# A change to a kernel

A Trainium2 kernel in raw Bass. Each change is traced through the code before it is run; then its result is given, and at the end why.

## The inputs

From the reference program:

~~~python
kernel_name = 'mk_seq_postln_d2_jaxref_r8_f0d519'
~~~

The reference program's inputs, by name, type and shape:

~~~text
L0_attn_x: float32 [4, 1024, 128]
L0_attn_in_proj_w: float32 [772, 128]
L0_attn_conv_w: float32 [512, 4]
L0_attn_conv_b: float32 [512]
L0_attn_dt_bias: float32 [4]
L0_attn_A_log: float32 [4]
L0_attn_D: float32 [4]
L0_attn_norm_w: float32 [256]
L0_attn_out_proj_w: float32 [128, 256]
L0_attn_gate_w: float32 [512, 128]
L0_attn_up_w: float32 [512, 128]
L0_attn_down_w: float32 [128, 512]
L0_attn_mixer_scale: float32 [128]
L0_attn_mlp_scale: float32 [128]
L0_ffn_W: float32 [8, 128, 128]
L0_ffn_b: float32 [8, 128]
L0_ffn_Wg: float32 [8, 128]
L0_ffn_bg: float32 [8]
L1_attn_ln_g: float32 [128]
L1_attn_ln_b: float32 [128]
L1_attn_w_qkv: float32 [128, 384]
L1_attn_b_qkv: float32 [384]
L1_attn_w_rel: float32 [8, 16]
L1_attn_w_out: float32 [128, 128]
L1_attn_b_out: float32 [128]
L1_ffn_w_gate: float32 [128, 8]
L1_ffn_c_fc: float32 [8, 128, 384]
L1_ffn_c_proj: float32 [8, 192, 128]
~~~

## The kernel

This version passes the check below. Parts that the changes do not touch are left out, as marked.

~~~python
from contextlib import ExitStack
import numpy as np
import concourse.bass as bass
from concourse import mybir
F32 = mybir.dt.float32
BF16 = mybir.dt.bfloat16
I32 = mybir.dt.int32
U32 = mybir.dt.uint32
ALU = mybir.AluOpType
ACT = mybir.ActivationFunctionType
AX = mybir.AxisListType
P = 128
# ... lines 13 to 15 left out
NT = L // P
HALF = L // 2
HT = NT // 2
D_INNER = 256
NSTATE = 128
SSM_HEADS = 4
SSM_DIM = D_INNER // SSM_HEADS
TAPS = 4
CONV_TILES = (D_INNER + 2 * NSTATE) // P
# ... lines 25 to 29 left out
HD = D // HEADS
QUAD = 4
# ... lines 32 to 37 left out
OWN_ROWS = len(PARTS) * HD
# ... lines 39 to 41 left out
VSTEP = HD + 1
# ... lines 43 to 57 left out
PROJECTED = [(0, n) for n in range(6)] + [(1, n) for n in range(6)]
CONVOLVED = [i for i, (H, n) in enumerate(PROJECTED) if n < CONV_TILES]
N_PROJ = len(PROJECTED)
N_CONV = len(CONVOLVED)
# ... lines 62 to 71 left out
TURN_NO = {kind_b: i for i, kind_b in enumerate(TURNS)}
# ... lines 73 to 82 left out
def build(nc, t):
    with ExitStack() as ctx:
        def sb(name, shape, dt=F32):
            return ctx.enter_context(nc.sbuf_tensor(name, shape, dt))
# ... lines 87 to 96 left out
        ident = sb("ident", [P, P])
        ident16 = sb("ident16", [P, P], BF16)
        ones = sb("ones", [P, P])
        ones16 = sb("ones16", [P, P], BF16)
        upto = sb("upto", [P, P])
        after = sb("after", [P, P])
# ... lines 103 to 106 left out
        w_in = sb("w_in", [P, 2 * D_INNER + 2 * NSTATE + SSM_HEADS])
        conv_w = sb("conv_w", [P, CONV_TILES, TAPS])
        conv_b = sb("conv_b", [P, CONV_TILES])
        dt_bias = sb("dt_bias", [P, SSM_HEADS])
        a_neg = sb("a_neg", [P, SSM_HEADS])
# ... lines 112 to 127 left out
        w_qkv = sb("w_qkv", [P, 3 * D])
        b_q = sb("b_q", [P, 1])
        b_k = sb("b_k", [P, 1])
        b_v = sb("b_v", [P, D])
        w_proj = sb("w_proj", [P, D])
        b_proj = sb("b_proj", [P, D])
        rel_own = sb("rel_own", [P, 1])
        rel_other = sb("rel_other", [P, 1])
        M_COLS, T_COLS = 16396, 14136
        space = sb("space", [P, M_COLS + T_COLS])
        M, T = space[:, 0:M_COLS], space[:, M_COLS:M_COLS + T_COLS]
        raw = M[:, 0:4108].rearrange("p (f n) -> p f n", f=CONV_TILES)
# ... lines 140 to 149 stand in the diff
        AQ = M[0:SCORE_ROWS + SHIFT_PARTS, 0:8192].bitcast(BF16).rearrange("p (h n) -> p h n", h=HEADS)
        BK = M[0:SCORE_ROWS + SHIFT_PARTS, 8192:16384].bitcast(BF16).rearrange("p (h n) -> p h n", h=HEADS)
        hidT = T[:, 0:4096].rearrange("p (f n) -> p f n", f=HID_TILES)
        junk = T[:, 0:1024].rearrange("p (t d) -> p t d", t=NT)
        x1n = T[:, 2048:3072].rearrange("p (t d) -> p t d", t=NT)
        silu_g = T[:, 4096:5120].rearrange("p (s n) -> p s n", s=2)
        g3T = T[0:3 * E, 5120:5632].bitcast(BF16)
        gT = T[0:E, 5632:6656]
        xs = T[:, 6656:8704].rearrange("p (s n) -> p s n", s=XS_SLOTS)
        qrest = T[:, 5632:6656]
        qf = T[:, 6656:7680]
        kf = T[:, 7680:8704]
# ... lines 162 to 190 left out
        mix_sq = sb("mix_sq", [P, NT])
        rstd_mix = sb("rstd_mix", [P, NT])
        ss = sb("ss", [P, NT])
        rstd3 = sb("rstd3", [P, NT])
        o_rec = sb("o_rec", [P, HT, QUAD])
        smax = sb("smax", [P, 2, 16])
        shift16 = sb("shift16", [P, SHIFT_PARTS, 16], BF16)
        shiftT = sb("shiftT", [SHIFT_PARTS * 16, P], BF16)
        dtz = sb("dtz", [P, NT, SSM_HEADS])
        dtu = sb("dtu", [P, NT, SSM_HEADS])
        dts = sb("dts", [P, NT, SSM_HEADS])
        dts2 = sb("dts2", [P, NT, SSM_HEADS])
# ... lines 203 to 209 stand in the diff
        hst = sb("hst", [P, 2, SSM_HEADS, SSM_DIM])
        hdec = sb("hdec", [P, SSM_HEADS, SSM_DIM])
        lg = sb("lg", [P, NT, E])
        sc = sb("sc", [P, NT, E])
        red = sb("red", [P, NT])
        top8 = sb("top8", [P, NT, 8])
        idx8 = sb("idx8", [P, NT, 8], U32)
        idxf = sb("idxf", [P, NT, 8])
        pick = sb("pick", [P, TOPK, NT, E])
        pw = sb("pw", [P, TOPK, NT, E])
        gsel = sb("gsel", [P, NT, E])
        grest = sb("grest", [P, NT, E])
# ... lines 222 to 236 left out
        def carve(cols):
            place[0] += cols
            assert place[0] <= M_COLS
            return M[:, place[0] - cols:place[0]]
# ... lines 241 to 247 left out
        place[0] = 0
        res = carve(B * NT * TOPK * D).rearrange("p (b t d) -> p b t d", b=B, t=NT)
        fin = carve(B * NT * D).rearrange("p (b t d) -> p b t d", b=B, t=NT)
        fin_mv = carve(4 * NT).rearrange("p (s t k) -> p s t k", s=2, t=NT)
        fin_var = carve(2 * NT).rearrange("p (s t) -> p s t", s=2)
        fin_rstd = carve(2 * NT).rearrange("p (s t) -> p s t", s=2)
        fin_shift = carve(2 * NT).rearrange("p (s t) -> p s t", s=2)
        ex_ids = sb("ex_ids", [P, 2, CAP_TILES], U32)
        ps = ctx.enter_context(nc.psum_tensor("ps", [P, 8, HALF], F32))
        def sem(name):
            return ctx.enter_context(nc.semaphore(name))
        S = type("Stages", (), {n: sem(n) for n in """
# ... lines 260 to 267 stand in the diff
            qk_psum v_psum q_ready k_ready q_part k_part q_rest k_rest v_ready rows_stored v_stored dve_step
            pos_back rows_back0 rows_back1 rows_back2 rows_back3 v_back0 v_back1
            s_psum s_max shift_hi shift_cut shiftT_psum shiftT_sb shift_stored shift_back
            st_psum p_ready pv_done pv_evac pvT_psum o_recip o_ready tbank_free
            oT_psum oT_sb proj_out res_bias x3_kept pick16_ready rank_psum slot_ready row_ids scattered rows_out
            """.split()})
        x_loaded = [sem(f"x_loaded{s}") for s in range(2)]
        v_back = S.v_back0, S.v_back1
        rows_back = S.rows_back0, S.rows_back1, S.rows_back2, S.rows_back3
        ex_loaded = [sem(f"ex_loaded{s}") for s in range(EX_SLOTS)]
        ex_tr, ex_xT_ready, ex_up, ex_silu_ready, ex_hid_ready, ex_down, ex_out_ready, ex_ids_ready, all_scattered = (
            sem(n) for n in "ex_tr ex_xT_ready ex_up ex_silu_ready ex_hid_ready ex_down ex_out_ready ex_ids_ready "
# ... lines 280 to 298 left out
        def bank(i):
            return ps[:, i, :]
        def tiles4(i):
            return ps[:, i, :].rearrange("p (t d) -> p t d", t=HT)
        def per_tile(ap):
            return ap.unsqueeze(2).to_broadcast([P, ap.shape[1], D])
# ... lines 305 to 311 left out
        TRB, STUB, SEGB, YB, OUTB = 0, 1, 2, 3, 4
        SB, STB, PVB, TB = 0, 4, 6, 7
        MIX_BANK = OUTB, YB
        def proj_bank(i):
            return OUTB if i % 2 == 0 else YB
# ... lines 317 to 330 left out
        ] + [(d_col[SSM_DIM * (h % 2):SSM_DIM * (h % 2 + 1), h // 2:h // 2 + 1], row(t["D"][h:h + 1], SSM_DIM))
             for h in range(SSM_HEADS)] + [
# ... lines 333 to 344 left out
        LAST_MAMBA = max(s for s, (m, p, q) in enumerate(SLOTS) if m is not None)
        @block.sync
        def _(sp):
# ... lines 348 to 362 left out
            sp.dma_start(expert_in.rearrange("(p c) d -> p c d", p=P),
                         blank[:].unsqueeze(1).to_broadcast([P, E * CAPACITY // P, ROW])).then_inc(S.zero_filled, 16)
# ... lines 365 to 367 left out
            def store_rows(b):
                for s in range(3):
                    sp.wait_ge(S.q_part, 3 * b + s + 1)
                    for n, (qp, kp) in enumerate(PARTS):
# ... lines 372 to 375 left out
                    for n, (qp, kp) in enumerate(PARTS):
# ... lines 377 to 386 left out
            def position_rows():
                sp.wait_ge(S.pos_stored, 2 * 16)
                for n, (qp, kp) in enumerate(PARTS):
                    lo = OWN_ROWS + HD * n
                    sp.dma_start(AQ[lo:lo + HD, :, :], pos_q_parts[qp].unsqueeze(1)
                                 .to_broadcast([HD, HEADS, L])).then_inc(S.pos_back, 16)
                    sp.dma_start(BK[lo:lo + HD, :, :], pos_k_parts[kp]).then_inc(S.pos_back, 16)
                sp.dma_start(BK[SCORE_ROWS:SCORE_ROWS + SHIFT_PARTS].rearrange("p h (r n) -> p (h r) n", n=P),
                             ones16[0:SHIFT_PARTS].unsqueeze(1).to_broadcast([SHIFT_PARTS, HEADS * NT, P])).then_inc(S.pos_back, 16)
            def values_of(b):
                sp.dma_start(v_now[:, b % 2].rearrange("p t n -> p (t n)"), v_rows[b]).then_inc(v_back[b % 2], 16)
            for s, (m, p, q) in enumerate(SLOTS):
# ... lines 399 to 401 left out
                if s == LAST_MAMBA + 1:
                    sp.wait_ge(S.x1_ready, 2 * B)
# ... lines 404 to 458 left out
        def _(pe):
            def transposes(src, dst, done, n=HT):
                for i in range(n):
                    last = nc.tensor.transpose(tile(dst, i), src(i), ident[:])
                last.then_inc(done, 1)
            def tile(a, n):
                return a[:, n * P:(n + 1) * P]
            def mm(out, lhsT, rhs, first=True, last=True):
                return nc.tensor.matmul(out, lhsT, rhs, start=first, stop=last)
            def turned(kind, b):
                return 2 * TURN_NO[kind, b]
            def input_turned(b):
                pe.wait_ge(S.in_norm, 2 * b + 2)
                if b >= 1:
                    pe.wait_ge(S.xdt_ready, NT * b)
                    pe.wait_ge(S.gm_ready, NT * b)
                    pe.wait_ge(S.btok_ready, NT * b)
                    pe.wait_ge(S.h_ready, NT * b)
                    pe.wait_ge(S.mix_var, 2 * b)
                for H, to in enumerate((TRB, STUB)):
                    transposes(lambda i: xin_n[:, H * HT + i, :], bank(to), S.in_T_psum)
# ... lines 480 to 486 stand in the diff
                last.then_inc(S.dt_psum, 1)
# ... lines 488 to 494 stand in the diff
                H, n = PROJECTED[i]
                pe.wait_ge(S.in_T, 2 * b + H + 1)
                if i >= 2:
                    pe.wait_ge(S.proj_used, N_PROJ * b + i - 1)
                elif b >= 1:
                    pe.wait_ge(S.x1_ready, 2 * b - 1 + i)
                mm(bank(proj_bank(i)), tile(w_in, (n + 2) % 6), xinT[:, half(H)]).then_inc(S.proj_psum, 1)
            def chunk_front(b, c):
                if c == 0:
                    pe.wait_ge(S.xbc_ready, N_CONV * b + CONV_TILES)
                if c == HT:
                    pe.wait_ge(S.xbc_ready, N_CONV * b + N_CONV)
                if c >= 1:
                    pe.wait_ge(S.xdt_ready, NT * b + c)
                    pe.wait_ge(S.gm_ready, NT * b + c)
                    pe.wait_ge(S.btok_ready, NT * b + c)
                for i, f in enumerate((0, 1, 2)):
                    nc.tensor.transpose(tile(bank(TRB), i), tile(xbc[:, f], c), ident[:])
                mm(tile(bank(TRB), 3), tile(xbc[:, 2], c), tile(xbc[:, 3], c)).then_inc(S.tr_psum, 1)
            def chunk_after(b, c):
                pe.wait_ge(S.aU_ready, NT * b + c + 1)
# ... lines 516 to 532 stand in the diff
                elif c % 2 == 0:
# ... lines 534 to 546 stand in the diff
                pe.wait_ge(S.sq_ready, HT * b + 2 * H + 2)
# ... lines 548 to 553 stand in the diff
                for i in range(HT):
                    n = H * HT + i
                    for j in range(2):
                        mm(tile(bank(MIX_BANK[H]), i), tile(zg[:, j], n), w_out[:, j], j == 0, j == 1)
                    for j in range(2):
                        last = mm(bank(STUB)[:, n:n + 1], tile(y1[:, j], n), ones[:, 0:1], j == 0, j == 1)
                last.then_inc(S.mix_psum, 1)
            def rows_turned_tail(b):
                pe.wait_ge(S.xs_ready, 2 * E * (b + 1))
                for H in range(2):
                    pe.wait_ge(S.normed, 6 * b + 4 + H + 1)
                    transposes(lambda i: xn[:, H * HT + i, :], bank(6 + H), S.xT_psum)
            def qkv(b):
                for i in range(2):
                    for H in range(2):
# ... lines 569 to 572 left out
                        mm(bank(((5, 6), (7, 5))[i][H]), tile(w_qkv, i), xnT[:, half(H)]).then_inc(S.qk_psum, 1)
                for H in range(2):
                    pe.wait_ge(*((S.q_ready, 2 * b + 2), (S.k_ready, 2 * b + 1))[H])
                    for i in range(HT):
                        last = mm(tile(bank(6 + H), i), tile(xnT, H * HT + i), w_qkv[:, 2 * D:3 * D])
# ... lines 578 to 584 left out
            def hidden(b, n):
# ... lines 586 to 594 left out
                mm(bank(mlp_bank(2 * n)), tile(w_gate, f), xnT[:, half(H)]).then_inc(S.mlp_psum, 1)
                if n >= 1:
                    pe.wait_ge(S.gate_silu, 2 * HID_TILES * b + n)
                mm(bank(mlp_bank(2 * n + 1)), tile(w_up, f), xnT[:, half(H)]).then_inc(S.mlp_psum, 1)
            def down(b, H):
                pe.wait_ge(S.late_ready, N_LATE)
                pe.wait_ge(S.hid_ready, 2 * HID_TILES * b + 2 * HID_TILES - 1 + H)
                for i in range(HT):
                    for f in range(HID_TILES):
                        last = mm(tile(bank(5 + H), i), tile(hidT[:, f], H * HT + i), w_down[:, f], f == 0, f == HID_TILES - 1)
                last.then_inc(S.down_psum, 1)
            def rows_turned_moe(b):
                pe.wait_ge(S.hid_ready, 2 * HID_TILES * (b + 1))
                for H, to in enumerate((7, 5)):
                    pe.wait_ge(S.normed, 6 * b + H + 1)
                    transposes(lambda i: x2[:, H * HT + i, :], bank(to), S.xT_psum)
            def route(to, w):
                for i in range(NT):
                    last = mm(bank(to)[:, E * i:E * i + E], tile(xnT, i), w[:])
# ... lines 614 to 618 left out
            def gates_turned(b):
                pe.wait_ge(S.gsel_ready, b + 1)
                for n in range(NT):
                    last = nc.tensor.transpose(bank((7, 5)[n // HT])[0:E, (n % HT) * P:(n % HT + 1) * P], gsel[:, n, :], ident[:])
# ... lines 623 to 628 left out
            def gate_rows(b, k):
# ... lines 630 to 633 left out
                elif k == 1:
# ... lines 635 to 637 left out
                mm(bank(6 + k % 2), pick_rows[:, e, :], g3T[:, half(H)]).then_inc(S.gate_rows, 1)
            def expert_sum(b, k):
                H, e = k // E, k % E
                if e == 0:
# ... lines 642 to 645 left out
                    for i in range(HT):
                        mm(tile(bank(5), i), gT[:, (H * HT + i) * P:(H * HT + i + 1) * P], b_exp[:], i == 0, False)
# ... lines 648 to 650 left out
                for i in range(HT):
                    last = mm(tile(bank(5), i), tile(xs[:, k % XS_SLOTS], i), w_exp[:, e, :], False,
# ... lines 653 to 656 left out
            for m, p, q in SLOTS:
# ... lines 658 to 670 left out
                if p is not None:
                    pe.wait_ge(S.w_late, LATE_LOADED)
                    rows_turned_mlp(p)
                for n in range(2 * HID_TILES):
                    if p is not None:
                        hidden(p, n)
                    if m is not None:
                        project(m, 4 + n)
                if p is not None:
                    down(p, 0)
                    down(p, 1)
                if m is not None:
# ... lines 683 to 689 stand in the diff
                        gate_rows(p, 1)
# ... lines 691 to 703 stand in the diff
                        if c == 1:
                            route0(p)
                        if c == HT - 1:
                            gates_turned(p)
                        if c >= HT:
                            for k in range(4 * (c - HT), 4 * (c - HT) + 4):
                                expert_sum(p, k)
                if m is not None:
                    mix_out(m, 1)
            def score_matmul(pair, kh):
                N, i = pair // 16, pair % 16
                b, n = N // HALVES, N % HALVES
# ... lines 716 to 721 left out
                mm(bank(b0 + kh), AQ[0:SCORE_ROWS, head, q0:q0 + P], BK[0:SCORE_ROWS, head, half(kh)]).then_inc(S.s_psum, 1)
# ... lines 723 to 733 left out
            def weight_matmul(unit):
# ... lines 735 to 740 left out
                mm(bank(STB + unit % 2), BK[:, head, kt * P:(kt + 1) * P], AQ[:, head, half(N % 2)]).then_inc(S.st_psum, 1)
            def pv_burst(step):
# ... lines 743 to 749 left out
                for g in range(QUAD):
                    lo = VSTEP * (QUAD * (n // 2) + g)
                    last = mm(bank(PVB)[32 * g:32 * g + 32, :], v_now[:, b % 2, kt, lo:lo + 32],
# ... lines 753 to 761 left out
            def heads_projected(b, H, to):
                pe.wait_ge(S.oT_sb, 2 * b + H + 1)
                for i in range(HT):
                    last = mm(tile(bank(to), i), tile(xnT, H * HT + i), w_proj[:])
# ... lines 766 to 772 left out
            def rank_sums(b, to):
                pe.wait_ge(S.pick16_ready, b + 1)
                m = pick16[:].rearrange("p t e -> p (t e)")
                mm(bank(to)[:, 0:NT * E], before16[:], m)
                mm(bank(to)[:, NT * E:2 * NT * E], ones16[:], m).then_inc(S.rank_psum, 1)
# ... lines 778 to 802 left out
            pe.wait_ge(S.x1_ready, 2 * B)
# ... lines 804 to 847 left out
            def rows_turned(e):
# ... lines 849 to 851 left out
                for i in range(CAP_TILES):
                    last = nc.tensor.transpose(tile(bank(7 * (e % 2)), i), ex_in[:, e % EX_SLOTS, i, 0:D], ident[:])
                last.then_inc(ex_tr, 1)
            def up(e, j):
# ... lines 856 to 859 left out
                for k in range(2):
                    last = mm(bank(1 + 2 * j + k)[0:FFH], cfc[:, e % EX_SLOTS, k * D_GATE + j * FFH:k * D_GATE + (j + 1) * FFH],
                              ex_xT[:, e % 2])
                last.then_inc(ex_up, 1)
            def down1(e):
# ... lines 865 to 868 left out
                for i in range(CAP_TILES):
                    for j in range(2):
                        last = mm(tile(bank(5 + s), i), ex_hid[0:FFH, s, j, i * P:(i + 1) * P], cproj[:, e % EX_SLOTS, j],
# ... lines 872 to 884 left out
        def _(act):
# ... lines 886 to 890 left out
            def xnT_free(kind, b):
# ... lines 892 to 897 left out
                elif kind == "mlp":
                    act.wait_ge(S.mlp_psum, 4 * HID_TILES * (b + 1))
                elif kind == "moe":
# ... lines 901 to 911 left out
                act.wait_ge(x_loaded[b % 2], 16 * (b // 2) + 16)
                if b >= 1:
                    act.wait_ge(S.in_T_psum, 2 * b)
                    act.wait_ge(S.in_norm, 2 * b)
                squares(xin[:, b % 2], ss_in, S.ss1, xin_n)
            def mixed_squares(b, H):
                act.wait_ge(S.x1_ready, 2 * b + H + 1)
                if b == 0:
                    act.wait_ge(S.parts_cut, 6)
                else:
                    act.wait_ge(S.down_psum, 2 * b)
                    act.wait_ge(S.rstd3_ok, 2 * b - 1 + H)
# ... lines 924 to 931 stand in the diff
            def step_exp(b):
                act.wait_ge(S.dt_abs, b + 1)
                nc.scalar.activation(dtu[:], dts[:], ACT.Exp, scale=-1.0).then_inc(S.dt_u, 1)
            def decays(b):
# ... lines 936 to 942 stand in the diff
                lo = H * HALF
                if i == 0 and b >= 1:
                    act.wait_ge(S.mix_psum, 2 * b)
                    act.wait_ge(S.conv_done, N_CONV * b)
                act.wait_ge(S.proj_psum, N_PROJ * b + i + 1)
                if n < CONV_TILES:
                    nc.scalar.activation(raw[:, n, TAPS - 1 + lo:TAPS - 1 + lo + HALF], bank(proj_bank(i)), ACT.Copy)\
                        .then_inc(S.proj_used, 1)
                else:
                    nc.scalar.activation(zg[:, n - CONV_TILES, half(H)], bank(proj_bank(i)), ACT.Silu).then_inc(S.proj_used, 1)
            def tap(b, j):
                H, f = PROJECTED[CONVOLVED[j]]
                if j == 0:
# ... lines 956 to 962 stand in the diff
                                     scale=conv_w[:, f, 0:1], bias=conv_b[:, f:f + 1]).then_inc(S.tap0, 1)
            def silu_conv(b, j):
                H, f = PROJECTED[CONVOLVED[j]]
                act.wait_ge(S.conv_done, N_CONV * b + j + 1)
                nc.scalar.activation(xbc[:, f, half(H)], xbc[:, f, half(H)], ACT.Silu).then_inc(S.xbc_ready, 1)
            def evac_queries(b):
                for H in range(2):
                    act.wait_ge(S.qk_psum, 4 * b + H + 1)
                    nc.scalar.activation(qf[:, half(H)], bank(5 + H), ACT.Identity,
                                         scale=float(HD) ** -0.5, bias=b_q[:]).then_inc(S.q_ready, 1)
            def cut_part(b, s):
                if s == 0:
# ... lines 975 to 986 left out
            def route_exp(nth):
                act.wait_ge(S.route_shift, 2 * nth + 2)
                nc.scalar.activation(sc[:], lg[:], ACT.Exp).then_inc(S.route_exp, 1)
            def evac_gates(b):
                act.wait_ge(S.gT_psum, b + 1)
                for H in range(2):
                    last = nc.scalar.activation(gT[:, half(H)], bank((7, 5)[H])[0:E], ACT.Copy)
                last.then_inc(S.gT_sb, 1)
            def chunk_copy(b, c):
                act.wait_ge(S.tr_psum, NT * b + c + 1)
                act.wait_ge(S.gm_ready, NT * b + c + 1)
                if c >= 2:
                    act.wait_ge(S.stu_psum, (NT - 1) * b + c - 1)
# ... lines 1000 to 1010 stand in the diff
                nc.scalar.activation(y1[:, :, own2], zg[:, :, own2], ACT.Square, scale=float(D_INNER) ** -0.5).then_inc(S.sq_ready, 1)
            input_squares(0)
            act.wait_ge(S.w_early, EARLY_LOADED)
            nc.scalar.activation(a_neg[:], a_neg[:], ACT.Exp).then_inc(S.a_exp, 1)
            act.wait_ge(S.prepared, 1)
            for m, p, q in SLOTS:
                if m is not None:
                    evac_input(m)
                if p is not None:
                    mixed_squares(p, 1)
                if m is not None:
                    step_exp(m)
# ... lines 1023 to 1038 left out
                for n in range(2 * HID_TILES):
                    if p is not None:
                        gate_silu(p, n)
                    if m is not None:
                        evac_projection(m, 4 + n)
                        if 4 + n in CONVOLVED:
                            tap(m, CONVOLVED.index(4 + n))
                        if n >= 1:
                            silu_conv(m, n - 1)
                    if q is not None and n in (1, 3):
                        cut_part(q, (n + 1) // 2)
                if m is not None:
# ... lines 1051 to 1066 stand in the diff
                        if c == 0:
                            evac_T("moe", p, (7, 5))
                        if c == 2:
                            route_exp(p)
                        if c == HT - 1:
                            evac_gates(p)
                    if m is not None and m + 1 < B and c == HT + 1:
                        input_squares(m + 1)
                if m is not None:
                    gated_squares(m, HT - 1)
                    mixed_squares(m, 0)
            def evac_pv(N):
                act.wait_ge(S.pv_done, NT * (N + 1))
# ... lines 1080 to 1115 left out
            for unit in range(32 * HALVES * B):
# ... lines 1117 to 1122 left out
                nc.scalar.activation(prob[:, QUAD * (step % PROB_SETS) + unit % QUAD, :], bank(STB + unit % 2), ACT.Exp)\
# ... lines 1124 to 1169 left out
        def _(pool):
# ... lines 1171 to 1175 left out
            const(g.memset(ident[:], 0.0))
            const(g.memset(upto[:], 1.0))
            const(g.memset(after[:], 1.0))
            const(g.memset(before16[:], 1.0))
            const(g.memset(ident16[:], 0.0))
            const(g.memset(ones[:], 1.0))
# ... lines 1182 to 1187 left out
            const(g.affine_select(out=ident[:], in_=ident[:], compare_op=ALU.not_equal, fill=1.0, **sel))
            const(g.affine_select(out=ident16[:], in_=ident16[:], compare_op=ALU.not_equal, fill=1.0, **sel))
            const(g.affine_select(out=after[:], in_=after[:], compare_op=ALU.is_gt, fill=0.0, **sel))
            flip = dict(channel_multiplier=-1, pattern=[[1, P]], base=0)
            const(g.affine_select(out=upto[:], in_=upto[:], compare_op=ALU.is_ge, fill=0.0, **flip))
# ... lines 1193 to 1210 left out
                if b >= 1:
                    pool.wait_ge(S.in_norm, 2 * b)
                inverse_root(ss_in[:], RMS_EPS, rstd_in[:], S.ss1, NT * b + NT, S.rstd_in_ok, b + 1)
            def mix_root(b, H):
                if b >= 1:
                    pool.wait_ge(S.x1_ready, 2 * b - 1 + H)
                inverse_root(mix_sq[:, own(H)], 1e-5, rstd_mix[:, own(H)], S.mix_var, 2 * b + H + 1, S.mix_rstd, 2 * b + H + 1)
            def mlp_root(b, H):
                if b >= 1:
                    pool.wait_ge(S.xn3, 2 * b - 1 + H)
                inverse_root(ss[:, own(H)], RMS_EPS, rstd3[:, own(H)], S.ss3, NT * b + HT * (H + 1), S.rstd3_ok, 2 * b + H + 1)
            def norm_root(kind, nth, H):
# ... lines 1223 to 1231 stand in the diff
                                av[:, c].unsqueeze(2).to_broadcast([P, SSM_HEADS, P]), ALU.mult).then_inc(S.aU_ready, 1)
            def chunk_decays(b, c):
                pool.wait_ge(S.decay_exp, b + 1)
                pool.wait_ge(S.xdt_ready, NT * b + c + 1)
                if c >= 2:
                    pool.wait_ge(S.stu_psum, (NT - 1) * b + c - 1)
                g.tensor_tensor(xw[:, c % 2], xdt[:, c % 2],
                                decay[:, 0, c].unsqueeze(2).to_broadcast([P, SSM_HEADS, SSM_DIM]),
                                ALU.mult).then_inc(S.xw_ready, 1)
                pool.wait_ge(S.h_ready, NT * b + c + 1)
                g.tensor_tensor(hdec[:], hst[:, c % 2],
                                decay[:, 1, c].unsqueeze(2).to_broadcast([P, SSM_HEADS, SSM_DIM]),
                                ALU.mult).then_inc(S.hdec_ready, 1)
            def skip_rows(b):
                pool.wait_ge(S.x1_ready, 2 * b + 2)
# ... lines 1247 to 1251 left out
            for m, p, q in SLOTS:
                if p is not None:
                    mlp_root(p, 1)
                if m is not None:
                    decays_so_far(m, 0)
                    decays_so_far(m, 1)
                    if m >= 1:
                        pool.wait_ge(S.y_psum, NT * m)
                    g.memset(hst[:, 0], 0.0).then_inc(S.h_ready, 1)
# ... lines 1261 to 1283 left out
            def bias_rows(b):
                pool.wait_ge(S.normed, 6 * b + 6)
                g.tensor_tensor(kept(b), kept(b), b_proj[:].unsqueeze(1).to_broadcast([P, NT, D]), ALU.add).then_inc(S.res_bias, 1)
# ... lines 1287 to 1328 left out
        def _(dve):
# ... lines 1330 to 1357 left out
            def late_preparations():
# ... lines 1359 to 1363 left out
                v.tensor_tensor(w_down[:], w_down[:], mlp_row[:].unsqueeze(1).to_broadcast([P, HID_TILES, D]), ALU.mult)\
# ... lines 1365 to 1392 left out
            def route_logits(nth, at, bias):
                dve.wait_ge(S.route_psum, nth + 1)
                src = bank(at)[:, 0:NT * E].rearrange("p (t e) -> p t e", t=NT)
                if bias is not None:
                    v.tensor_tensor(lg[:], src, bias[:].unsqueeze(1).to_broadcast([P, NT, E]), ALU.add).then_inc(S.route_shift, 1)
# ... lines 1398 to 1400 left out
            def route_shift(nth):
                mine.link(v.tensor_reduce(red[:], lg[:], AX.X, ALU.max))
                v.tensor_tensor(lg[:], lg[:], red[:].unsqueeze(2).to_broadcast([P, NT, E]), ALU.subtract).then_inc(S.route_shift, 1)
            def route_shares(nth):
# ... lines 1405 to 1407 left out
                mine.link(v.tensor_tensor(lg[:], sc[:], red[:].unsqueeze(2).to_broadcast([P, NT, E]), ALU.mult))
# ... lines 1409 to 1416 left out
            def route_picks():
                mine.link(v.tensor_copy(idxf[:], idx8[:]))
                for k in range(TOPK):
                    last = mine.mark(v.tensor_tensor(pick[:, k], iota_e[:].unsqueeze(1).to_broadcast([P, NT, E]),
                                                     idxf[:, :, k:k + 1].to_broadcast([P, NT, E]), ALU.is_equal))
# ... lines 1422 to 1429 left out
            def step_sizes(b):
                dve.wait_ge(S.dt_psum, b + 1)
                if b >= 1:
                    dve.wait_ge(S.cum_psum, b)
                    dve.wait_ge(S.aU_ready, NT * b)
                mine.link(v.tensor_tensor(dtz[:], bank(SEGB)[:, 0:32].rearrange("p (t h) -> p t h", t=NT),
                                          dt_bias[:].unsqueeze(1).to_broadcast([P, NT, SSM_HEADS]), ALU.add))
# ... lines 1437 to 1448 left out
                v.tensor_tensor(av[:], dt[:], a_neg[:].unsqueeze(1).to_broadcast([P, NT, SSM_HEADS]), ALU.mult)\
                    .then_inc(S.a_ready, 1)
            def convolve(b, j):
                H, f = PROJECTED[CONVOLVED[j]]
                dve.wait_ge(S.tap0, N_CONV * b + j + 1)
                lo = H * HALF
                out = xbc[:, f, lo:lo + HALF]
                for k in range(1, TAPS):
                    ins = v.scalar_tensor_tensor(out, raw[:, f, lo + k:lo + k + HALF], conv_w[:, f, k:k + 1], out,
# ... lines 1458 to 1462 left out
            def chunk_inputs(b, c):
                dve.wait_ge(S.tr_psum, NT * b + c + 1)
                if c >= 2:
                    dve.wait_ge(S.y_psum, NT * b + c - 1)
                    dve.wait_ge(S.xw_ready, (NT - 1) * b + c - 1)
                elif b >= 1:
                    dve.wait_ge(S.y_psum, NT * b)
                v.tensor_tensor(xdt[:, c % 2], bank(TRB)[:, 0:D_INNER].rearrange("p (h d) -> p h d", h=SSM_HEADS),
                                dt[:, c].unsqueeze(2).to_broadcast([P, SSM_HEADS, SSM_DIM]), ALU.mult)\
                    .then_inc(S.xdt_ready, 1)
                v.tensor_tensor(Gm[:, c % 2], bank(TRB)[:, 3 * P:4 * P], upto[:], ALU.mult).then_inc(S.gm_ready, 1)
            def chunk_carry(b, c):
                dve.wait_ge(S.hdec_ready, (NT - 1) * b + c + 1)
                dve.wait_ge(S.stu_psum, (NT - 1) * b + c + 1)
# ... lines 1477 to 1492 stand in the diff
                if pair == 0:
                    dve.wait_ge(S.xbc_ready, N_CONV * b + N_CONV)
                    dve.wait_ge(S.proj_used, N_PROJ * b + N_PROJ)
                cols = slice(2 * P * pair, 2 * P * pair + 2 * P)
                for j in range(2):
                    v.scalar_tensor_tensor(y1[:, j, cols], xbc[:, j, cols], d_col[:, j:j + 1],
                                           bank(YB)[:, 2 * P * j:2 * P * j + 2 * P], ALU.mult, ALU.add).then_inc(S.y_used, 1)
                dve.wait_ge(S.y_used, NT * b + 2 * pair + 2)
                v.tensor_tensor(zg[:, :, cols], zg[:, :, cols], y1[:, :, cols], ALU.mult).then_inc(S.gated, 1)
            def mix_variance(b, H):
                dve.wait_ge(S.mix_psum, 2 * b + H + 1)
                v.tensor_copy(mix_sq[:, own(H)], bank(STUB)[:, H * HT:H * HT + HT]).then_inc(S.mix_var, 1)
            def mix_norm(b, H):
                dve.wait_ge(S.mix_rstd, 2 * b + H + 1)
# ... lines 1507 to 1509 left out
                for i in range(HT):
# ... lines 1511 to 1515 left out
                    else:
                        ins.then_inc(S.x1_ready, 1)
# ... lines 1518 to 1533 left out
            def gate_parts(b):
                for k in range(TOPK):
                    last = mine.mark(v.tensor_tensor(pw[:, k], pick[:, k], top8[:, :, k:k + 1].to_broadcast([P, NT, E]), ALU.mult))
# ... lines 1537 to 1572 left out
            def evac_values(b, H):
# ... lines 1574 to 1578 left out
                v.tensor_tensor(out, tiles4(6 + H).rearrange("p t (h d) -> p t h d", h=HEADS),
                                b_v[:].rearrange("p (h d) -> p h d", h=HEADS).unsqueeze(1)
                                .to_broadcast([P, HT, HEADS, HD]), ALU.add).then_inc(S.v_ready, 1)
# ... lines 1582 to 1590 left out
            for m, p, q in SLOTS:
# ... lines 1592 to 1607 left out
                if m is not None:
                    convolve(m, 2)
                if q is not None:
                    for H in range(2):
                        evac_values(q, H)
                    cut_rest(q, 0)
                for n in range(2 * HID_TILES):
                    if m is not None and n in (0, 3, 4, 5, 6):
                        convolve(m, 3 if n == 0 else n + 1)
                    if p is not None:
                        hidden(p, n)
                    if q is not None and n == 2:
                        cut_rest(q, 1)
# ... lines 1621 to 1627 stand in the diff
                if m == 0:
# ... lines 1629 to 1640 stand in the diff
                    if p is not None:
                        if c == 0:
                            for H in range(2):
                                normalise(xa, x2, H, 0, 6 * p + H)
                        if c == 1:
                            route_logits(p, 6, b_route0)
                            route_shift(p)
                        if c == 2:
                            route_shares(p)
                            route_best(range(NT))
                        if c == HT - 1:
                            route_which(range(NT))
                            route_picks()
                            gate_parts(p)
                            evac_parts(p)
                        if c >= HT:
                            for k in range(4 * (c - HT), 4 * (c - HT) + 4):
# ... lines 1658 to 1665 stand in the diff
                        mix_norm(m, 0)
                if p is not None:
                    expert_added(p, 1)
                if p is not None:
                    for H in range(2):
                        expert_norm(p, H)
                if m is not None:
                    mix_variance(m, 1)
                    mix_norm(m, 1)
            def pair_max(pair):
                N, i = pair // 16, pair % 16
                dve.wait_ge(S.s_psum, 2 * pair + 2)
# ... lines 1678 to 1693 left out
            def outputs(N):
# ... lines 1695 to 1703 left out
                v.tensor_tensor(out, o4[:, :, :, 0:HD], o_rec[:].unsqueeze(3).to_broadcast([P, HT, QUAD, HD]),
# ... lines 1705 to 1890 left out
~~~

## The check

Each version is built for the chip and then run in the instruction-level simulator with its race detector on. The run must end, and the outputs must be finite and agree with the reference within bounds. A version can fail by a data race, a semaphore race, a deadlock, NaN or inf, wrong values, a read of memory that it has not written, or a refusal by the build. The simulator fills memory that was never written with NaN and refuses most reads of bytes that still belong to an earlier tile.

## Change 1, to the kernel above

~~~diff
--- before.py
+++ after.py
@@ -140,10 +140,10 @@
         y1 = raw[:, 0:2, TAPS - 1:TAPS - 1 + L]
         xbc = M[:, 4108:8204].rearrange("p (f n) -> p f n", f=CONV_TILES)
         zg = M[:, 8204:10252].rearrange("p (j n) -> p j n", j=2)
-        xinT = M[:, 10252:11276]
-        EL = M[:, 10252:12300].rearrange("p (s k h n) -> p s k h n", s=2, k=2, h=SSM_HEADS)
+        EL = M[:, 10252:11276].rearrange("p (s h n) -> p s h n", s=2, h=SSM_HEADS)
+        ytok = M[:, 11276:11788].rearrange("p (s h n) -> p s h n", s=2, h=SSM_HEADS)
         Wm = M[:, 12300:13324].rearrange("p (s h n) -> p s h n", s=2, h=SSM_HEADS)
-        Cs = M[:, 13324:14348].rearrange("p (s h n) -> p s h n", s=2, h=SSM_HEADS)
+        xinT = M[:, 13324:14348]
         xdt = M[:, 14348:14860].rearrange("p (s h n) -> p s h n", s=2, h=SSM_HEADS)
         xw = M[:, 14860:15372].rearrange("p (s h n) -> p s h n", s=2, h=SSM_HEADS)
         xin_n = M[:, 15372:16396].rearrange("p (t d) -> p t d", t=NT)
@@ -203,7 +203,7 @@
         dtp = sb("dtp", [P, NT, SSM_HEADS])
         dt = sb("dt", [P, NT, SSM_HEADS])
         av = sb("av", [P, NT, SSM_HEADS])
-        decay = sb("decay", [P, 2, NT, SSM_HEADS])
+        decay = sb("decay", [P, 3, NT, SSM_HEADS])
         aU = sb("aU", [P, 2, SSM_HEADS, P])
         Gm = sb("Gm", [P, 2, P])
         btok = sb("btok", [P, 2, NSTATE])
@@ -260,8 +260,8 @@
             consts prep prepared a_exp w_early w_late late_ready pos_loaded pos_stored parts_cut zero_rows zero_filled v_blank
             ss1 rstd_in_ok in_norm in_T_psum in_T dt_psum dt_abs dt_u a_ready cum_psum decay_exp
             proj_psum proj_used tap0 conv_done xbc_ready
-            aU_ready tr_psum xdt_ready btok_ready gm_ready seg_psum l_ready cs_ready w_ready
-            y_psum stu_psum h_ready hdec_ready xw_ready y_used gated sq_ready mix_psum mix_var mix_rstd x1_ready
+            aU_ready tr_psum xdt_ready btok_ready gm_ready seg_psum l_ready yt_ready w_ready
+            y_psum stu_psum yi_psum h_ready hdec_ready xw_ready y_used gated sq_ready mix_psum mix_var mix_rstd x1_ready
             ss3 rstd3_ok xn3 xT_psum xnT_ready mlp_psum gate_silu hid_ready down_psum res_sum skip_sum
             ln_var ln_rstd eps_added normed route_psum route_shift route_exp
             gsel_ready g3_ready gT_psum gT_sb g3T_psum g3T_sb gate_rows xs_ready xs_used moe_added
@@ -480,7 +480,7 @@
             def step_sizes(b):
                 pe.wait_ge(S.in_T, 2 * b + 2)
                 if b >= 1:
-                    pe.wait_ge(S.l_ready, 2 * NT * b)
+                    pe.wait_ge(S.l_ready, NT * b)
                 for i in range(NT):
                     last = mm(bank(SEGB)[:, SSM_HEADS * i:SSM_HEADS * i + SSM_HEADS], tile(xinT, i),
                               w_in[:, 768:768 + SSM_HEADS])
@@ -488,7 +488,7 @@
             def decay_sums(b):
                 pe.wait_ge(S.a_ready, b + 1)
                 a32 = av[:].rearrange("p c h -> p (c h)")
-                for i, m in enumerate((after, ones)):
+                for i, m in enumerate((after, ones, upto)):
                     last = mm(bank(SEGB)[:, 32 * i:32 * i + 32], m[:], a32)
                 last.then_inc(S.cum_psum, 1)
             def project(b, i):
@@ -516,17 +516,20 @@
                 if c == 0:
                     pe.wait_ge(S.decay_exp, b + 1)
                 else:
-                    pe.wait_ge(S.l_ready, 2 * (NT * b + c))
+                    pe.wait_ge(S.l_ready, NT * b + c)
                 mm(bank(SEGB), after[:], aU[:, c % 2].rearrange("p h n -> p (h n)")).then_inc(S.seg_psum, 1)
-            def chunk_spread(b, c):
-                pe.wait_ge(S.l_ready, 2 * (NT * b + c) + 1)
-                mm(bank(SEGB), ones[:], aU[:, c % 2].rearrange("p h n -> p (h n)")).then_inc(S.seg_psum, 1)
             def chunk_state(b, c):
                 pe.wait_ge(S.xw_ready, (NT - 1) * b + c + 1)
                 pe.wait_ge(S.btok_ready, NT * b + c + 1)
                 pe.wait_ge(S.h_ready, NT * b + c + 1)
+                if b + c > 0:
+                    pe.wait_ge(S.yt_ready, NT * b + c)
                 mm(bank(STUB)[:, 0:D_INNER], btok[:, c % 2], xw[:, c % 2].rearrange("p h d -> p (h d)"))\
                     .then_inc(S.stu_psum, 1)
+            def chunk_carried(b, c):
+                pe.wait_ge(S.h_ready, NT * b + c + 1)
+                mm(bank(STUB)[:, D_INNER:2 * D_INNER], tile(xbc[:, 3], c), hst[:, c % 2].rearrange("p h d -> p (h d)"))\
+                    .then_inc(S.yi_psum, 1)
             def chunk_out(b, c):
                 if c == 0:
                     pe.wait_ge(S.proj_used, N_PROJ * b + N_PROJ)
@@ -534,13 +537,12 @@
                     pe.wait_ge(S.y_used, NT * b + c)
                 pe.wait_ge(S.xdt_ready, NT * b + c + 1)
                 pe.wait_ge(S.w_ready, NT * b + c + 1)
-                pe.wait_ge(S.cs_ready, NT * b + c + 1)
-                pe.wait_ge(S.h_ready, NT * b + c + 1)
-                for h in range(SSM_HEADS):
-                    lo = SSM_DIM * (h % 2)
-                    out = tile(bank(YB), 2 * (h // 2) + c % 2)[lo:lo + SSM_DIM]
-                    mm(out, xdt[:, c % 2, h], Wm[:, c % 2, h], True, False)
-                    last = mm(out, hst[:, c % 2, h], Cs[:, c % 2, h], False, True)
+                pe.wait_ge(S.yt_ready, NT * b + c + 1)
+                for j in range(2):
+                    out = tile(bank(YB), 2 * j + c % 2)
+                    for h in range(2):
+                        mm(out[SSM_DIM * h:SSM_DIM * h + SSM_DIM], xdt[:, c % 2, 2 * j + h], Wm[:, c % 2, 2 * j + h], True, False)
+                    last = mm(out, ytok[:, c % 2, 2 * j:2 * j + 2].rearrange("p h d -> p (h d)"), ident[:], False, True)
                 last.then_inc(S.y_psum, 1)
             def mix_out(b, H):
                 pe.wait_ge(S.gated, HT * b + 2 * H + 2)
@@ -548,6 +550,7 @@
                 if H == 0:
                     pe.wait_ge(S.late_ready, N_LATE)
                     pe.wait_ge(S.h_ready, NT * b + NT)
+                    pe.wait_ge(S.yt_ready, NT * b + NT)
                 else:
                     pe.wait_ge(S.y_used, NT * b + NT)
                     pe.wait_ge(S.mix_var, 2 * b + 1)
@@ -683,7 +686,6 @@
                     decay_sums(m)
                     chunk_front(m, 0)
                     chunk_after(m, 0)
-                    chunk_spread(m, 0)
                 for c in range(NT):
                     if p is not None and c == HT:
                         gate_rows(p, 0)
@@ -691,13 +693,13 @@
                     if m is not None:
                         if c < NT - 1:
                             chunk_state(m, c)
+                        chunk_carried(m, c)
+                        if c < NT - 1:
                             chunk_front(m, c + 1)
                             chunk_after(m, c + 1)
                         else:
                             mix_out(m, 0)
                         chunk_out(m, c)
-                        if c < NT - 1:
-                            chunk_spread(m, c + 1)
                     if p is not None:
                         if c == 0:
                             rows_turned_moe(p)
@@ -924,8 +926,7 @@
                 squares(x1[:, own(H)], ss[:, own(H)], S.ss3, junk[:, own(H)])
             def evac_input(b):
                 if b >= 1:
-                    act.wait_ge(S.w_ready, NT * b)
-                    act.wait_ge(S.cs_ready, NT * b)
+                    act.wait_ge(S.proj_psum, N_PROJ * b)
                 for H, at in enumerate((TRB, STUB)):
                     act.wait_ge(S.in_T_psum, 2 * b + H + 1)
                     nc.scalar.activation(xinT[:, half(H)], bank(at), ACT.Copy).then_inc(S.in_T, 1)
@@ -936,7 +937,8 @@
                 act.wait_ge(S.cum_psum, b + 1)
                 if b >= 1:
                     act.wait_ge(S.hdec_ready, (NT - 1) * b)
-                nc.scalar.activation(decay[:].rearrange("p s c h -> p (s c h)"), bank(SEGB)[:, 0:64], ACT.Exp)\
+                    act.wait_ge(S.yt_ready, NT * b)
+                nc.scalar.activation(decay[:].rearrange("p s c h -> p (s c h)"), bank(SEGB)[:, 0:96], ACT.Exp)\
                     .then_inc(S.decay_exp, 1)
             def evac_projection(b, i):
                 H, n = PROJECTED[i]
@@ -956,7 +958,7 @@
                     act.wait_ge(S.consts, N_CONSTS)
                     if b >= 1:
                         act.wait_ge(S.y_used, NT * b)
-                        act.wait_ge(S.cs_ready, NT * b)
+                        act.wait_ge(S.yi_psum, NT * b)
                         act.wait_ge(S.tr_psum, NT * b)
                 act.wait_ge(S.proj_used, N_PROJ * b + CONVOLVED[j] + 1)
                 nc.scalar.activation(xbc[:, f, half(H)], raw[:, f, H * HALF:(H + 1) * HALF], ACT.Identity,
@@ -1000,11 +1002,11 @@
                 elif b >= 1:
                     act.wait_ge(S.stu_psum, (NT - 1) * b)
                 nc.scalar.activation(btok[:, c % 2], bank(TRB)[:, 2 * P:3 * P], ACT.Copy).then_inc(S.btok_ready, 1)
-            def chunk_exp(b, c, k):
-                act.wait_ge(S.seg_psum, 2 * (NT * b + c) + k + 1)
+            def chunk_exp(b, c):
+                act.wait_ge(S.seg_psum, NT * b + c + 1)
                 if c >= 2:
-                    act.wait_ge(*((S.w_ready, NT * b + c - 1), (S.cs_ready, NT * b + c - 1))[k])
-                nc.scalar.activation(EL[:, c % 2, k].rearrange("p h n -> p (h n)"), bank(SEGB), ACT.Exp).then_inc(S.l_ready, 1)
+                    act.wait_ge(S.w_ready, NT * b + c - 1)
+                nc.scalar.activation(EL[:, c % 2].rearrange("p h n -> p (h n)"), bank(SEGB), ACT.Exp).then_inc(S.l_ready, 1)
             def gated_squares(b, pair):
                 act.wait_ge(S.gated, HT * b + pair + 1)
                 own2 = slice(2 * P * pair, 2 * P * pair + 2 * P)
@@ -1051,16 +1053,14 @@
                     silu_conv(m, N_CONV - 1)
                     decays(m)
                     chunk_copy(m, 0)
-                    chunk_exp(m, 0, 0)
-                    chunk_exp(m, 0, 1)
+                    chunk_exp(m, 0)
                     if m == 0:
                         act.wait_ge(S.w_late, LATE_LOADED)
                         nc.scalar.activation(pick_rows[:].rearrange("k e n -> k (e n)"), pick_in, ACT.Copy).then_inc(S.late_ready, 1)
                 for c in range(NT):
                     if m is not None and c < NT - 1:
                         chunk_copy(m, c + 1)
-                        chunk_exp(m, c + 1, 0)
-                        chunk_exp(m, c + 1, 1)
+                        chunk_exp(m, c + 1)
                     if m is not None and c in (2, 4, 6):
                         gated_squares(m, c // 2 - 1)
                     if p is not None:
@@ -1223,9 +1223,9 @@
                 inverse_root(mv[:, kind, own(H), 1], LN_EPS, rstd[:, kind, own(H)], S.ln_var, nth + 1, S.ln_rstd, nth + 1)
             def decays_so_far(b, c):
                 if c >= 2:
-                    pool.wait_ge(S.seg_psum, 2 * (NT * b + c) - 2)
+                    pool.wait_ge(S.seg_psum, NT * b + c - 1)
                 elif b >= 1:
-                    pool.wait_ge(S.seg_psum, 2 * NT * b)
+                    pool.wait_ge(S.seg_psum, NT * b)
                 if c == 0:
                     pool.wait_ge(S.a_ready, b + 1)
                 g.tensor_tensor(aU[:, c % 2], upto[:].unsqueeze(1).to_broadcast([P, SSM_HEADS, P]),
@@ -1477,16 +1477,20 @@
                 v.tensor_tensor(hst[:, (c + 1) % 2].rearrange("p h d -> p (h d)"), hdec[:].rearrange("p h d -> p (h d)"),
                                 bank(STUB)[:, 0:D_INNER], ALU.add).then_inc(S.h_ready, 1)
             def chunk_weights(b, c):
-                dve.wait_ge(S.l_ready, 2 * (NT * b + c) + 1)
+                dve.wait_ge(S.l_ready, NT * b + c + 1)
                 dve.wait_ge(S.gm_ready, NT * b + c + 1)
-                v.tensor_tensor(Wm[:, c % 2], EL[:, c % 2, 0], Gm[:, c % 2].unsqueeze(1).to_broadcast([P, SSM_HEADS, P]),
+                v.tensor_tensor(Wm[:, c % 2], EL[:, c % 2], Gm[:, c % 2].unsqueeze(1).to_broadcast([P, SSM_HEADS, P]),
                                 ALU.mult).then_inc(S.w_ready, 1)
-            def chunk_outer(b, c):
-                dve.wait_ge(S.l_ready, 2 * (NT * b + c) + 2)
-                if c == HT:
-                    dve.wait_ge(S.xbc_ready, N_CONV * b + N_CONV)
-                v.tensor_tensor(Cs[:, c % 2], xbc[:, 3, c * P:(c + 1) * P].unsqueeze(1).to_broadcast([P, SSM_HEADS, P]),
-                                EL[:, c % 2, 1], ALU.mult).then_inc(S.cs_ready, 1)
+            def chunk_scaled(b, c):
+                dve.wait_ge(S.yi_psum, NT * b + c + 1)
+                if c == 0:
+                    dve.wait_ge(S.decay_exp, b + 1)
+                if c >= 2:
+                    dve.wait_ge(S.y_psum, NT * b + c - 1)
+                elif b >= 1:
+                    dve.wait_ge(S.y_psum, NT * b)
+                v.tensor_tensor(ytok[:, c % 2], bank(STUB)[:, D_INNER:2 * D_INNER].rearrange("p (h d) -> p h d", h=SSM_HEADS),
+                                decay[:, 2, c].unsqueeze(2).to_broadcast([P, SSM_HEADS, SSM_DIM]), ALU.mult).then_inc(S.yt_ready, 1)
             def gate(b, pair):
                 dve.wait_ge(S.w_late, LATE_LOADED)
                 dve.wait_ge(S.y_psum, NT * b + 2 * pair + 2)
@@ -1621,7 +1625,6 @@
                 if m is not None:
                     chunk_inputs(m, 0)
                     chunk_weights(m, 0)
-                    chunk_outer(m, 0)
                 if p is not None:
                     for H in range(2):
                         skip_sum(p, H)
@@ -1629,12 +1632,12 @@
                     late_preparations()
                 for c in range(NT):
                     if m is not None and c < NT - 1:
+                        chunk_carry(m, c)
+                        chunk_scaled(m, c)
                         chunk_inputs(m, c + 1)
-                        chunk_carry(m, c)
                         chunk_weights(m, c + 1)
-                        if c < HT:
-                            chunk_outer(m, c + 1)
                     if m is not None and c == NT - 1:
+                        chunk_scaled(m, c)
                         mix_variance(m, 0)
                     if m == 0:
                         position_parts(c)
@@ -1658,8 +1661,6 @@
                                 expert_inputs(p, k)
                                 if k == E + 1:
                                     expert_added(p, 0)
-                    if m is not None and HT <= c < NT - 1:
-                        chunk_outer(m, c + 1)
                     if m is not None and c % 2 == 1:
                         gate(m, c // 2)
                     if m is not None and c == NT - 1:
~~~

### Trace

1. The hunks, in order.
- Layout of `M`: `EL` shrinks to columns 10252:11276, `ytok` is new at 11276:11788, `Cs` goes, and `xinT` moves to 13324:14348.
- `decay` grows to `[P, 3, NT, SSM_HEADS]`.
- Semaphores: `cs_ready` goes; `yt_ready` and `yi_psum` are new.
- PE `step_sizes`, `chunk_after`: `l_ready` counts halve; `chunk_spread` goes.
- PE `decay_sums`: a third matmul with `upto` into SEGB 64:96.
- PE `chunk_state`: new wait on `yt_ready`; new `chunk_carried` writes STUB 256:512.
- PE `chunk_out`: per `j`, two 64-partition matmuls with start, then one 128-partition matmul `ytok` by `ident` without start, in YB.
- PE `mix_out`: wait `yt_ready` at H=0. The PE loop calls `chunk_carried`.
- ACT `evac_input`, `decays`, `tap`, `chunk_exp`: waits replaced, added or recounted; Exp over 96 columns.
- Pool `decays_so_far`: `seg_psum` counts halve.
- DVE `chunk_weights` recounted, `chunk_outer` replaced by `chunk_scaled`, loop reordered.

2. Sizes. `M[:, 15372:16396]` holds `xin_n` as NT×D = 1024 and `xinT` holds L = 1024, so NT = 8, HT = 4, HALF = 512. `ytok` is 512 columns = 2 slots × 4 heads × 64. `decay` flattens to 3×8×4 = 96, equal to `bank(SEGB)[:, 0:96]`. Its growth is 128 bytes per partition.

3. Counts. `seg_psum` and `l_ready` now rise once per chunk, 8 per batch. `chunk_after(b, c)` waits `l_ready >= 8b+c`, the Exp of chunk c-1 out of SEGB. `chunk_exp` waits `seg_psum >= 8b+c+1`. Pool rewrites `aU[:, c % 2]` after `seg_psum >= 8b+c-1`, the matmul of chunk c-2: for c=2 that is 1, chunk 0. `yi_psum` and `yt_ready` rise for c = 0..7, since PE calls `chunk_carried` on every c and DVE calls `chunk_scaled` both for `c < NT - 1` and for `c == NT - 1`. The counts agree.

4. Bank STUB, `chunk_state` against `chunk_carried` and DVE. PE writes 0:256 (`stu_psum`) then 256:512 (`yi_psum`) back to back in one bank. `chunk_carry(b, c)` reads 0:256 after `dve.wait_ge(S.stu_psum, (NT - 1) * b + c + 1)` only. Trip c=0, b=0: `stu_psum` reaches 1 when the state matmul ends; DVE then reads `bank(STUB)[:, 0:D_INNER]` once `hdec_ready >= 1`. Meanwhile PE's next instruction, `chunk_carried(0, 0)`, waits only `h_ready >= 1`, which `chunk_state` already passed. So PE writes STUB 256:512 on all 128 partitions while DVE may read STUB 0:256. Does any wait order them? `chunk_carry` has no wait on `yi_psum`. Its other wait, `hdec_ready`, comes from Pool after `decay_exp`, `xdt_ready`, `h_ready >= 8b+c+1` and, for c >= 2, `stu_psum` of chunk c-2; none follows `yi_psum` of chunk c. Earlier DVE instructions (`chunk_weights(m, c)`, `chunk_scaled(m, c-1)`) wait on chunk c's Exp and chunk c-1's `yi_psum`; `chunk_after(c)` is issued by PE before `chunk_carried(c)`. In the reverse direction, `chunk_carried` waits `h_ready >= 8b+c+1`, while `chunk_carry(c)` raises it to 8b+c+2. No order exists either way, on every c from 0 to 6. The Trainium skill, page "PSUM — Partial Sum Buffer", states that two engines on one bank and quadrant at once raise a collision even on disjoint columns. `hdec` is made right after `xw` on Pool, so the DVE read is ready about when `stu_psum` fires, which is when the second matmul runs. This is an unordered same-bank pair.

5. Bank STUB, other pairs. `chunk_state(c)` rewriting the bank after `chunk_scaled(c-1)` read it: `pe.wait_ge(S.yt_ready, NT * b + c)` closes it. After `chunk_carry(c-1)`: `h_ready >= 8b+c+1`. `chunk_carried(b, 7)` has no `chunk_state` before it and waits `h_ready >= 8b+8`, raised by `chunk_carry(6)`. DVE then runs `chunk_scaled(6)`, reading STUB 256:512 after that increment. Does PE wait for it? In the c=6 trip PE runs `chunk_out(m, 6)` with `pe.wait_ge(S.yt_ready, NT * b + c + 1)` = 8b+7, which is `chunk_scaled(6)`, before `chunk_carried(7)` is issued. Closed. `mix_out(m, 0)` writes STUB 0:4 after `yt_ready >= 8b+8`.

6. The written-bits in YB. For j, the h=0 matmul has start on partitions 0:64 and h=1 on 64:128; by the same skill page, start clears bits only on the quadrants written, so h=1 leaves h=0's bits set. The `ident` matmul then adds on all 128 partitions. j=1 clears j=0's bits only after j=0's group has ended, and matmuls complete in program order as the Trainium skill page "TensorE: Matmul & The Clock Gate" states. The lhsT `ytok[:, s, 2j:2j+2]` is [128 tokens, 128] contiguous fp32 in SBUF, transposed into (h d) × token, the layout of the output. Both STUB matmuls are single start-stop groups, so clearing bits harms neither.

7. Values. `chunk_carried` contracts the state dim: `xbc[:, 3]` tile is [state, token], `hst` is [state, (h d)], output [token, (h d)]. `upto` as lhsT gives for token t the sum of `av` over s <= t, matching the old `ones` by `aU` product. Scaling by `decay[:, 2, c]` per token and head gives the same term as `Cs`. The DVE op has one PSUM input and one SBUF input, legal.

8. `ytok`, `hst`, `xbc` reuse. `chunk_scaled` writes slot c%2 after `y_psum >= 8b+c-1`. `chunk_carry(c)` writes `hst[(c+1)%2]`, last read by `chunk_carried(c-1)`; DVE waited `yi_psum` for c-1 in `chunk_scaled(c-1)` earlier in its stream. The Pool memset of `hst[:, 0]` waits `y_psum >= 8m`, after all carried matmuls. `chunk_carried` reads `xbc[:, 3]` after PE's `xbc_ready` waits in `chunk_front`; `tap` overwrites it after `yi_psum >= 8b`. `Wm[:, c%2]` is rewritten after `chunk_inputs` waits on `y_psum` for c-2.

9. `xinT`, no longer shared with `EL`. `evac_input` waits `proj_psum >= 12b`, and PE's `step_sizes` read precedes in its stream. `EL` at c = 0, 1 of batch b >= 1 lost its guard through `evac_input`; `decays` waits `yt_ready >= 8b`, and `chunk_scaled(7)` follows `chunk_weights(7)` on DVE, which covers the last reads.

10. Deadlock. Trip c: PE `chunk_carried(c)` needs `h_ready`, already there. DVE does carry, scaled, then `chunk_inputs(c+1)` needing `tr_psum` from `chunk_front(c+1)`, which needs only chunk c's inputs. At c=7 PE does carried, then `mix_out` waits `yt_ready` 8b+8, given by `chunk_scaled(7)` ahead of `mix_variance`. No cycle appears.

11. Weighing. Counts, values, accumulation and reuse hold. The one fault is step 4: the PE write of STUB 256:512 and the DVE read of STUB 0:256 share a bank with no semaphore between them, from chunk 0 of batch 0 onward. The forecast is a PSUM bank conflict reported as a data race at `chunk_carry` against `chunk_carried`.

Verdict before the run: it fails with a data race (chance of passing: 10 in 100).

### Result

The version failed with a data race.

~~~text
PsumBankConflict: PSUM bank conflict (core 0): DVE READ(ps) and the earlier PE WRITE(ps) both use PSUM bank 1, partitions 0-31, and nothing orders them: the earlier instruction is PE instruction #38 and engine DVE is only synchronized with PE instructions through #37.
Prior Instruction I-503 :  PE Matmult wait:S[h_ready]>=1 out=[dt.float32@ps_set+768:[[4096, 128], [1, 256]]] in=[dt.float32@hst_set:[[512, 128], [1, 256]], dt.float32@space_set+7180:[[30532, 128], [1, 128]]] start_tensor_calc=True stop_tensor_calc=True tile_size=(128, 128) tile_position=(0, 0)  update:S[yi_psum]++1
Current Instruction I-12924 : DVE TensorTensor wait:S[stu_psum]>=1 out=[dt.float32@hst_set+256:[[512, 128], [1, 256]]] in=[dt.float32@hdec_set:[[256, 128], [1, 256]], dt.float32@ps_set+512:[[4096, 128], [1, 256]]] op=AluOpType.add  update:S[h_ready]++1
~~~

## Trying a fix

Step 4 found this fault. PE instruction #38, I-503, is `chunk_carried(0, 0)`, writing bank 1 from `ps_set+768`; DVE I-12924 is `chunk_carry(0, 0)`, reading from `ps_set+512` and synchronized only through #37. The read needs a wait on `yi_psum` for its chunk.

~~~diff
--- before.py
+++ after.py
@@ -1475,4 +1475,5 @@
                 dve.wait_ge(S.hdec_ready, (NT - 1) * b + c + 1)
                 dve.wait_ge(S.stu_psum, (NT - 1) * b + c + 1)
+                dve.wait_ge(S.yi_psum, NT * b + c + 1)
                 v.tensor_tensor(hst[:, (c + 1) % 2].rearrange("p h d -> p (h d)"), hdec[:].rearrange("p h d -> p (h d)"),
                                 bank(STUB)[:, 0:D_INNER], ALU.add).then_inc(S.h_ready, 1)
~~~

`chunk_carried(b, c)` raises `yi_psum` to 8b+c+1 and needs only `h_ready` of 8b+c+1, so the new DVE wait closes the pair without a cycle. The next STUB writes already wait for `h_ready` and `yt_ready`. The count has stride NT because chunk 7 also raises it. The remaining risk is a later fault in left-out lines or in the mixed-width accumulation in YB; the traced orders make a pass likely. Chance of passing: 86 in 100.

The patched version passed the check.

The run confirms that the added `yi_psum` wait orders each `chunk_carry` read behind both STUB matmuls; nothing was run on a chip. It cures the fault and keeps the whole change, giving up only the overlap of the read with `chunk_carried`, which the bank rule forbids. The older `stu_psum` wait is now implied by PE order. Issuing `chunk_carried` before `chunk_state` would be another place, with the `yt_ready` wait moved along.

## Why change 1 failed

The rule is that two engines may not use one PSUM bank and quadrant unordered, even on disjoint columns; step 4 cites the Trainium skill page for it. In the original kernel the next STUB writers, `chunk_state` and `mix_out`, waited on the `h_ready` that this read raises; the new matmul does not. On a chip an overlap would give status 1004 and mostly wrong read data, here going into `hst`.

The trace in hindsight. Step 4 decided it. Two sentences elsewhere overstate. Step 3 gives `chunk_after` the `l_ready` wait on every chunk, while at c = 0 it waits `decay_exp` instead. Step 10 says `chunk_front(c+1)` needs only chunk c's inputs, while at c+1 = HT it also waits `xbc_ready`.

Three points went beyond the printed lines or the run. Step 4's "ready about when `stu_psum` fires" is a timing guess; the message reports only the missing order. Its "every c from 0 to 6" passes over left-out DVE lines, and the message confirms c = 0 alone. Step 9's "`step_sizes` read precedes in its stream" likely rests on a left-out call. The patched version keeps the YB accumulation and the `upto` sums, so steps 6 and 7 hold in the simulator.

To carry over. When a new matmul is placed in spare columns of a PSUM bank that another engine already reads, check that every read of that bank and quadrant by the other engine is ordered against the new matmul, whatever columns it reads. For instance, the reader waits on a count that the new matmul or a later one raises, as in the patch, or the matmul waits on a count that the reader raises, as `chunk_state` and `mix_out` do here. A reader's wait on the matmul that wrote its own columns does not order it against a matmul issued after that one. If the writers are reordered instead, check that the wait on the previous chunk's reader sits on whichever matmul now comes first.
